# Down-projection steps of the mixture: first-stage matmul layout, the PSUM-to-SBUF regrouping copies, and the split of the staging work over three engines

A Trainium2 kernel in raw Bass, reviewed for correctness before it was run.

## The reference

~~~python
import numpy as np
import jax
import jax.numpy as jnp
def _softmax(x, axis=-1):
    return jax.nn.softmax(x, axis=axis)
def _gelu(x):
    return jax.nn.gelu(x, approximate=True)
def _silu(x):
    return jax.nn.silu(x)
def _sigmoid(x):
    return jax.nn.sigmoid(x)
def _layernorm(x, axis=-1, eps=1e-05):
    m = jnp.mean(x, axis=axis, keepdims=True)
    v = jnp.var(x, axis=axis, keepdims=True)
    return (x - m) / jnp.sqrt(v + eps)
def _scatter_add(tgt, idx, src, axis=0):
    return tgt.at[idx].add(src)
def _segment_sum(src, seg, n):
    return jax.ops.segment_sum(src, seg, n)
kernel_name = 'mk_perceiver_d1_seqx_r2_bea2ff'
def setup_inputs(seed: int=0):
    np.random.seed(seed)
    _w = jnp.asarray
    def _rec_inputs():
        import jax
        import jax.numpy as jnp
        _rk = jax.random.key(seed)
        x = 7.22e-05 + 1 * jax.random.normal(jax.random.fold_in(_rk, 1), (32, 64, 512), jnp.float32)
        _lenS = 64 - jax.random.randint(jax.random.fold_in(_rk, 7), (32,), 0, max(1, 64 // 4) + 1, jnp.int32)
        _lenS2 = 1601 - jax.random.randint(jax.random.fold_in(_rk, 8), (32,), 0, max(1, 1601 // 4) + 1, jnp.int32)
        _ctx_1024P = jax.random.normal(jax.random.fold_in(_rk, 11), (32, 16, 512), jnp.float32)
        _ctx_1024c = jax.random.dirichlet(jax.random.fold_in(_rk, 511), 0.3 * jnp.ones((16,), jnp.float32), (32, 1601))
        _ctx_1024t = jnp.einsum('bsk,bkd->bsd', _ctx_1024c, _ctx_1024P)
        _ctx_1024t = _ctx_1024t * jax.lax.rsqrt(jnp.mean(jnp.square(_ctx_1024t)) + 1e-12) * 0.953939
        ctx_1024 = 4.13588e-05 + 0.999923 * (_ctx_1024t + 0.3 * jax.random.normal(jax.random.fold_in(_rk, 611), (32, 1601, 512), jnp.float32))
        return (x, ctx_1024)
    x, ctx_1024 = _rec_inputs()
    def _L0_xattn_setup():
        import jax, jax.numpy as jnp
        import numpy as np
        B, SQ, SK, D = (4, 1024, 1024, 512)
        key = jax.random.key(seed)
        ks = jax.random.split(key, 8)
        s = 1.0 / np.sqrt(D)
        return {'input_seq': jax.random.normal(ks[0], (B, SQ, D), jnp.float32), 'condition_seq': jax.random.normal(ks[1], (B, SK, D), jnp.float32), 'Wq': jax.random.normal(ks[2], (D, D), jnp.float32) * s, 'bq': jnp.zeros((D,), jnp.float32), 'Wk': jax.random.normal(ks[3], (D, D), jnp.float32) * s, 'bk': jnp.zeros((D,), jnp.float32), 'Wv': jax.random.normal(ks[4], (D, D), jnp.float32) * s, 'bv': jnp.zeros((D,), jnp.float32)}
    _L0_xattn_all = _L0_xattn_setup()
    _L0_xattn_in = {k: v for k, v in _L0_xattn_all.items() if k in ('Wq', 'bq', 'Wk', 'bk', 'Wv', 'bv')}
    del _L0_xattn_all
    def _L0_attn_setup():
        import jax, jax.numpy as jnp
        import numpy as np
        import math
        DIM = 512
        HEADS = 16
        HEAD_DIM = DIM // HEADS
        key = jax.random.key(seed)
        ks = jax.random.split(key, 7)
        b, n = (2, 1024)
        scale = 1.0 / math.sqrt(DIM)
        x = jax.random.normal(ks[0], (b, n, DIM), dtype=jnp.float32)
        Wq = jax.random.normal(ks[1], (DIM, DIM), dtype=jnp.float32) * scale
        Wk = jax.random.normal(ks[2], (DIM, DIM), dtype=jnp.float32) * scale
        Wv = jax.random.normal(ks[3], (DIM, DIM), dtype=jnp.float32) * scale
        Wo = jax.random.normal(ks[4], (DIM, DIM), dtype=jnp.float32) * scale
        bo = jnp.zeros((DIM,), dtype=jnp.float32)
        denom_bias = jnp.zeros((1, HEADS, 1, 1), dtype=jnp.float32)
        return {'x': x, 'Wq': Wq, 'Wk': Wk, 'Wv': Wv, 'Wo': Wo, 'bo': bo, 'denom_bias': denom_bias}
    _L0_attn_all = _L0_attn_setup()
    _L0_attn_in = {k: v for k, v in _L0_attn_all.items() if k in ('Wq', 'Wk', 'Wv', 'Wo', 'bo', 'denom_bias')}
    del _L0_attn_all
    def _L0_ffn_setup():
        import jax, jax.numpy as jnp
        import numpy as np
        D_MODEL = 512
        D1, D2 = (32, 32)
        F1, F2 = (64, 64)
        E = 64
        TOP_K = 2
        def kmoe(x_flat, W_router, A, B, scale, bias, d_in1, d_in2, d_out1, d_out2, top_k):
            logits = x_flat @ W_router.T
            vals, idx = jax.lax.top_k(logits, top_k)
            probs = jax.nn.softmax(vals, axis=-1)
            xs = x_flat.reshape(-1, d_in1, d_in2)
            Ag = A[idx]
            Bg = B[idx]
            Y = jnp.einsum('nkoi,nij,nkpj->nkop', Ag, xs, Bg)
            out = jnp.einsum('nkop,nk->nop', Y, probs).reshape(-1, d_out1 * d_out2)
            return out * scale + bias
        key = jax.random.key(seed)
        ks = jax.random.split(key, 12)
        s = 0.02
        return {'x': jax.random.normal(ks[0], (4, 1024, D_MODEL), dtype=jnp.float32), 'W_up': jax.random.normal(ks[1], (E, D1 * D2), dtype=jnp.float32) * s, 'A_up': jax.random.normal(ks[2], (E, F1, D1), dtype=jnp.float32) * s, 'B_up': jax.random.normal(ks[3], (E, F2, D2), dtype=jnp.float32) * s, 'scale_up': jnp.ones((1,), dtype=jnp.float32), 'bias_up': jnp.zeros((F1 * F2,), dtype=jnp.float32), 'W_down': jax.random.normal(ks[4], (E, F1 * F2), dtype=jnp.float32) * s, 'A_down': jax.random.normal(ks[5], (E, D1, F1), dtype=jnp.float32) * s, 'B_down': jax.random.normal(ks[6], (E, D2, F2), dtype=jnp.float32) * s, 'scale_down': jnp.ones((1,), dtype=jnp.float32), 'bias_down': jnp.zeros((D1 * D2,), dtype=jnp.float32)}
    _L0_ffn_all = _L0_ffn_setup()
    _L0_ffn_in = {k: v for k, v in _L0_ffn_all.items() if k in ('W_up', 'A_up', 'B_up', 'scale_up', 'bias_up', 'W_down', 'A_down', 'B_down', 'scale_down', 'bias_down')}
    del _L0_ffn_all
    return {'x': x, 'ctx_1024': ctx_1024, 'L0_xattn_Wq': _L0_xattn_in['Wq'], 'L0_xattn_bq': _L0_xattn_in['bq'], 'L0_xattn_Wk': _L0_xattn_in['Wk'], 'L0_xattn_bk': _L0_xattn_in['bk'], 'L0_xattn_Wv': _L0_xattn_in['Wv'], 'L0_xattn_bv': _L0_xattn_in['bv'], 'L0_attn_Wq': _L0_attn_in['Wq'], 'L0_attn_Wk': _L0_attn_in['Wk'], 'L0_attn_Wv': _L0_attn_in['Wv'], 'L0_attn_Wo': _L0_attn_in['Wo'], 'L0_attn_bo': _L0_attn_in['bo'], 'L0_attn_denom_bias': _L0_attn_in['denom_bias'], 'L0_ffn_W_up': _L0_ffn_in['W_up'], 'L0_ffn_A_up': _L0_ffn_in['A_up'], 'L0_ffn_B_up': _L0_ffn_in['B_up'], 'L0_ffn_scale_up': _L0_ffn_in['scale_up'], 'L0_ffn_bias_up': _L0_ffn_in['bias_up'], 'L0_ffn_W_down': _L0_ffn_in['W_down'], 'L0_ffn_A_down': _L0_ffn_in['A_down'], 'L0_ffn_B_down': _L0_ffn_in['B_down'], 'L0_ffn_scale_down': _L0_ffn_in['scale_down'], 'L0_ffn_bias_down': _L0_ffn_in['bias_down']}
def reference(x, ctx_1024, L0_xattn_Wq, L0_xattn_bq, L0_xattn_Wk, L0_xattn_bk, L0_xattn_Wv, L0_xattn_bv, L0_attn_Wq, L0_attn_Wk, L0_attn_Wv, L0_attn_Wo, L0_attn_bo, L0_attn_denom_bias, L0_ffn_W_up, L0_ffn_A_up, L0_ffn_B_up, L0_ffn_scale_up, L0_ffn_bias_up, L0_ffn_W_down, L0_ffn_A_down, L0_ffn_B_down, L0_ffn_scale_down, L0_ffn_bias_down):
    import jax
    import jax.numpy as jnp
    def _L0_xattn_ref(input_seq, condition_seq, Wq, bq, Wk, bk, Wv, bv):
        import jax, jax.numpy as jnp
        import numpy as np
        B, SQ, SK, D = (4, 1024, 1024, 512)
        q = jnp.einsum('bsd,ed->bse', input_seq, Wq) + bq
        k = jnp.einsum('btd,ed->bte', condition_seq, Wk) + bk
        v = jnp.einsum('btd,ed->bte', condition_seq, Wv) + bv
        scores = jnp.einsum('bse,bte->bst', q, k)
        attn = jax.nn.softmax(scores, axis=-1)
        attended = jnp.einsum('bst,bte->bse', attn, v)
        return attended
    def _L0_attn_ref(x, Wq, Wk, Wv, Wo, bo, denom_bias):
        import jax, jax.numpy as jnp
        import numpy as np
        import math
        DIM = 512
        HEADS = 16
        HEAD_DIM = DIM // HEADS
        b, n, d = x.shape
        h, hd = (HEADS, HEAD_DIM)
        def split_heads(t):
            return t.reshape(b, n, h, hd).transpose(0, 2, 1, 3)
        q = split_heads(x @ Wq.T)
        k = split_heads(x @ Wk.T)
        v = split_heads(x @ Wv.T)
        sim = jnp.einsum('bhid,bhjd->bhij', q, k) / math.sqrt(hd)
        causal_mask = jnp.triu(jnp.ones((n, n), dtype=bool), k=1)
        neg = -jnp.finfo(sim.dtype).max
        sim = jnp.where(causal_mask, neg, sim)
        sim_max = jnp.max(sim, axis=-1, keepdims=True)
        exp_sim = jnp.exp(sim - sim_max)
        denom = jnp.sum(exp_sim, axis=-1, keepdims=True) + jnp.exp(denom_bias)
        attn = exp_sim / denom
        out = jnp.einsum('bhij,bhjd->bhid', attn, v)
        out = out.transpose(0, 2, 1, 3).reshape(b, n, d)
        return out @ Wo.T + bo
    def _L0_ffn_ref(x, W_up, A_up, B_up, scale_up, bias_up, W_down, A_down, B_down, scale_down, bias_down):
        import jax, jax.numpy as jnp
        import numpy as np
        D_MODEL = 512
        D1, D2 = (32, 32)
        F1, F2 = (64, 64)
        E = 64
        TOP_K = 2
        def kmoe(x_flat, W_router, A, B, scale, bias, d_in1, d_in2, d_out1, d_out2, top_k):
            logits = x_flat @ W_router.T
            vals, idx = jax.lax.top_k(logits, top_k)
            probs = jax.nn.softmax(vals, axis=-1)
            xs = x_flat.reshape(-1, d_in1, d_in2)
            Ag = A[idx]
            Bg = B[idx]
            Y = jnp.einsum('nkoi,nij,nkpj->nkop', Ag, xs, Bg)
            out = jnp.einsum('nkop,nk->nop', Y, probs).reshape(-1, d_out1 * d_out2)
            return out * scale + bias
        orig_shape = x.shape
        x_flat = x.reshape(-1, D1 * D2)
        h = kmoe(x_flat, W_up, A_up, B_up, scale_up, bias_up, D1, D2, F1, F2, TOP_K)
        h = jax.nn.gelu(h, approximate=False)
        y = kmoe(h, W_down, A_down, B_down, scale_down, bias_down, F1, F2, D1, D2, TOP_K)
        return y.reshape(*orig_shape[:-1], D_MODEL)
    x = x + _L0_xattn_ref(_layernorm(x, axis=-1), ctx_1024, L0_xattn_Wq, L0_xattn_bq, L0_xattn_Wk, L0_xattn_bk, L0_xattn_Wv, L0_xattn_bv)
    x = x + _L0_attn_ref(_layernorm(x, axis=-1), L0_attn_Wq, L0_attn_Wk, L0_attn_Wv, L0_attn_Wo, L0_attn_bo, L0_attn_denom_bias)
    x = x + _L0_ffn_ref(_layernorm(x, axis=-1), L0_ffn_W_up, L0_ffn_A_up, L0_ffn_B_up, L0_ffn_scale_up, L0_ffn_bias_up, L0_ffn_W_down, L0_ffn_A_down, L0_ffn_B_down, L0_ffn_scale_down, L0_ffn_bias_down)
    return x
_drawn_inputs = setup_inputs
def setup_inputs(seed=0):
    import zlib
    import numpy as np
    out = dict(_drawn_inputs(seed))
    spreads = {'L0_xattn_bq': (0.0, 0.1),
     'L0_xattn_bk': (0.0, 0.8),
     'L0_xattn_bv': (0.0, 0.1),
     'L0_attn_bo': (0.0, 0.1),
     'L0_attn_denom_bias': (0.0, 0.8),
     'L0_ffn_bias_up': (0.0, 0.8),
     'L0_ffn_bias_down': (0.0, 0.1)}
    factors = {'L0_ffn_W_up': 8.0,
     'L0_ffn_A_up': 8.0,
     'L0_ffn_B_up': 8.0,
     'L0_ffn_W_down': 8.0,
     'L0_ffn_A_down': 8.0,
     'L0_ffn_B_down': 8.0}
    for name, (base, spread) in spreads.items():
        noise = np.random.default_rng([zlib.crc32(name.encode()), seed]).standard_normal(out[name].shape)
        drawn = base * np.exp(spread * noise) if base else spread * noise
        out[name] = jnp.asarray(drawn.astype(out[name].dtype))
    for name, factor in factors.items():
        out[name] = (out[name] * factor).astype(out[name].dtype)
    return out
~~~

## The kernel before

This version passed the check below.

Parts that the change does not touch are left out, as marked.

~~~python
from contextlib import ExitStack
from math import e as EULER, prod
import concourse.bass as bass
from concourse import mybir
F32 = mybir.dt.float32
U32 = mybir.dt.uint32
ALU = mybir.AluOpType
ACT = mybir.ActivationFunctionType
AX = mybir.AxisListType
SPARE = {}
P = 128
SBUF = 53208
SEQS, SEQ, D, CTX = 32, 64, 512, 1601
DC = D // P
QUADS = SEQS // 4
QROWS = 4 * SEQ
EPS = 1e-5
HEADS = 16
HD = D // HEADS
HPC = P // HD
E = 64
D1, F1 = 32, 64
FULL = CTX // P
REST = CTX - FULL * P
RQ = REST // 4
TILES = FULL + 1
MASKED = -3.0e38
def apart(e, spare):
    e.sem_inc(spare[e.engine], 1)
def program(nc, a, out):
    ctx = ExitStack()
    with ctx:
        arena = ctx.enter_context(nc.sbuf_tensor("arena", [P, SBUF], F32))
        ps = ctx.enter_context(nc.psum_tensor("ps", [P, 8, 512], F32))
        def sem(name):
            return ctx.enter_context(nc.semaphore(name))
# ... lines 37 to 81 left out
class Signals:
    CREDIT = 8
# ... lines 84 to 105 left out
GTILES = (7, 6)
SLOTS = 5
RING = 4
STEPS_S = 16
PAIRS = SEQS // 2
# ... lines 111 to 163 left out
def prepare(nc, block, sem, area, spare, temp, ps, a, ident, qbias, halves, slots, qs, s_c, s_qs, s_qd, s_pad, prob_rest, first):
# ... lines 165 to 184 left out
    TB, RB, QB = 4, 5, 6
    SCORES = {4: (2, 3), 5: (2, 3), 6: (3, 3)}
# ... lines 187 to 192 left out
    S = Signals(sem, "pr_", {"dve": ("stat", "mv"), "pool": ("veps", "rstd")}, {"stat": 2, "mv": 2})
# ... lines 194 to 298 left out
    def _(act):
        def transposed(n, par):
            act.wait_ge(s_t, n * 2 + par + 1)
            if n >= 2:
                act.wait_ge(s_q, DC * (n - 1))
            act.copy(lnt[n][:, :, par::2], ps[:, TB, :].rearrange("p (c n) -> p c n", c=DC)).then_inc(s_te, 1)
        def results(n, h):
            act.wait_ge(s_q, n * DC + 2 * h + 2)
# ... lines 307 to 311 left out
        def row_parts(n):
            act.wait_ge(s_r, 2 * n + 1)
            act.copy(parts, ps[:, RB, 0:QROWS]).then_inc(s_re, 1)
        def row_biases(n):
            act.wait_ge(s_r, 2 * n + 2)
# ... lines 317 to 402 left out
def cross(nc, block, sem, zone, area, spare, temp, ps, a, ident, qbias, halves, slots, qs, s_c, s_qs, s_qd, early):
# ... lines 404 to 411 left out
    RAT = FULL * 32
    WIDTH = (RAT + RQ + 1, RAT + RQ, RAT + RQ, RAT + RQ)
    EXPS = 6
    TB, OB, AB = 4, 6, 7
# ... lines 416 to 443 left out
    def greatest(vec, p):
# ... lines 445 to 447 left out
        vec.wait_ge(s_mx, 4 * p + 4)
        vec.tensor_reduce(top, mx, AX.X, ALU.max, negate=True).then_inc(s_top, 1)
        vec.wait_ge(s_top, p + 1)
        if p:
# ... lines 452 to 470 left out
    def _(sp):
# ... lines 472 to 474 left out
        for p in range(PAIRS):
# ... lines 476 to 481 left out
            for k, first in ((2 * p + 5, 0), (2 * p + 6, 7)):
                for part in range(2):
                    if k < 2 * PAIRS:
                        sp.wait_ge(s_pv, TILES * p + min(first + (4, 7)[part], TILES))
                        load_context(sp, a, slots, s_c, k, parts=(part,))
            if p == PAIRS - 3:
# ... lines 488 to 516 left out
    def _(act):
# ... lines 518 to 523 left out
        def attended_out(p):
            act.wait_ge(s_at, p + 1)
            if p:
                act.wait_ge(s_atd, 16 * p)
            act.copy(att_t, ps[:, AB, :].rearrange("p (c n) -> p c n", c=DC)).then_inc(s_ate, 1)
        for p in range(PAIRS):
            if p:
# ... lines 531 to 535 left out
            for g in range(4):
# ... lines 537 to 542 left out
                else:
                    act.copy(probt[:, FULL, :], ps[:, TB + 1, 0:P]).then_inc(s_pte, 1)
        attended_out(PAIRS - 2)
        attended(PAIRS - 1)
# ... lines 547 to 602 left out
def self_attention(nc, block, sem, area, ps, a, ident, halves, tables, early, first):
    ITEMS = 4
# ... lines 605 to 622 left out
    SCALE = HD ** -0.5
    HALVES = (slice(0, D), slice(D, 2 * D))
# ... lines 625 to 627 left out
    S = Signals(sem, "se_", {
# ... lines 629 to 640 left out
    OUT, LAST_OUT = 4, 2
# ... lines 642 to 744 left out
    def _(vec):
# ... lines 746 to 768 left out
        def quad(i, u, more):
            q = i * 2 + u
            for mp in range(2):
# ... lines 772 to 778 left out
                for n in items:
                    done(vec, "sm", q * ITEMS + n + 1)
                    vec.tensor_reduce(nmx[n], sc[n], AX.X, ALU.max, negate=True).then_inc(S["mx"], 1)
                for n in items:
                    done(vec, "mx", q * ITEMS + n + 1)
# ... lines 784 to 833 left out
    def _(act):
# ... lines 835 to 837 left out
        def quad(q, more):
            for par in range(2):
                act.wait_ge(S["lt"], q * 2 + par + 1 + S.CREDIT)
                act.copy(lnt[:, :, par::2], ps[:, par, :].rearrange("p (c n) -> p c n", c=DC))\
                   .then_inc(S["lte"], 1)
            def projected(name, tile, half):
                done(act, name, q * 2 + half + 1)
                act.copy(tile[:, 2 * half:2 * half + 2, :],
                         ps[:, 2 if name == "q" else 3, :].rearrange("p (m n) -> p m n", m=2))\
                   .then_inc(S["qe" if name == "q" else "ke"], 1)
            def exponential(n):
                done(act, "sb", q * ITEMS + n + 1)
# ... lines 850 to 854 left out
            def probs_out(n):
                done(act, "pt", q * ITEMS + n + 1)
                act.copy(pt[n], ps[:, (0, 1, 4)[n], :].rearrange("p (h t) -> p h t", h=HPC)).then_inc(S["pte_a"], 1)
            projected("q", qt, 0)
            projected("k", kt, 0)
# ... lines 860 to 876 left out
            past(act, "pv", q + 1)
            act.copy(aot[:, 0::2, :], ps[:, 6, :].rearrange("p (m n) -> p m n", m=2)).then_inc(S["pve_a"], 1)
            if not more:
                first.one_hot_out(act, "up", 0, 0, 0)
# ... lines 881 to 884 left out
    def _(pe):
# ... lines 886 to 893 left out
        def quad(q, more):
            def project(name, half):
                n, bank = ("swq", 2) if name == "q" else ("swk", 3)
                for m in range(2 * half, 2 * half + 2):
# ... lines 898 to 1035 left out
def mixture_parts(sem, arena, over, area, low, top_area, early, ps, ident, h_at, tables):
    tab_up, tab_dn, wr_up, b_up, scales, iota = (tables[n] for n in ("up", "dn", "wr_up", "b_up", "scales", "iota"))
    T_N = QUADS // 2
    C, R = 4, 32
    STEPS, PIECE = 16, 4
    CREDIT = Signals.CREDIT
    KINDS = ("up", "dn")
    wr_at = over(F1 * E)
    oht_dn = over(2, 4, 2, E)
    ohx_dn = [over(2, 4, P) for _ in range(2)]
# ... lines 1046 to 1049 left out
    x2b, yt = (wr_at[:, u * 4 * D:(u + 1) * 4 * D].rearrange("p (t f) -> p t f", t=2) for u in range(2))
    st_a, st_b, st_h = ([area(512) for _ in range(2)] for _ in range(3))
    tab_st = [area(4, D1) for _ in range(2)]
    hb_at = top_area.at
    xft = top_area(2, 8, P)
    ohx_up, oht_up = top_area(2, 4, P), top_area(2, 4, 2, E)
    xt = top_area(2, R, D1)
    x3s = top_area(2, 2 * D)
    oht = {"up": oht_up, "dn": oht_dn}
    ohx_dn += [over(2, 4, P), area(2, 4, P)]
    mid = [area(512) for _ in range(2)]
    part = area(2, P)
    fold = area(E)
    lg = {k: area(2, E) for k in KINDS}
# ... lines 1064 to 1066 left out
    euler = area(2)
    h = h_at.rearrange("p (q j n) -> p q j n", q=PIECE, j=F1)
    hb = arena[:, hb_at:hb_at + 64 * P].rearrange("p (q j n) -> p q j n", q=PIECE, j=F1)
    h_of = [hb, h, hb, h]
    up = [f.rearrange("p (m r o) -> p m r o", m=4, r=R) for f in fac]
    dn = [f.rearrange("p (m n x) -> p m n x", m=2, n=STEPS) for f in fac]
    ohx_b = ohx_up[:, 1].rearrange("p (t k) (c d r) -> p k d t c r", k=2, d=2, c=2)
    ohx_d = ohx_dn[0]
    ohx_k = ohx_d[:, 1].rearrange("p (t k) n -> p k t n", k=2)
    ROW_BANKS = (2, 3, 6, 7)
    BY_ACT = ((0, 2, 4, 6), (0, 2, 4, 6, 7))
    s_x3, s_out = early.s_x3, early.s_out
    s_wr, s_x2, s_end, s_hd = sem("mo_wr"), sem("mo_x2"), sem("mo_end"), sem("mo_hd")
    s_h = [sem(f"mo_h{u}") for u in range(2)]
    s_xf, s_lgu, s_lgd, s_lgb = sem("mo_xf"), sem("mo_lgu"), sem("mo_lgd"), sem("mo_lgb")
    s_oh = {k: sem("mo_oh" + k) for k in KINDS}
    s_gu, s_gd = sem("mo_gu"), [sem(f"mo_gd{v}") for v in range(2)]
    s_s1, s_s2 = sem("mo_s1"), sem("mo_s2")
    s_xfe, s_gelu, s_stx = sem("mo_xfe"), sem("mo_gelu"), sem("mo_stx")
    s_me = sem("mo_me")
    s_fold, s_xt, s_part, s_bias = sem("mo_fold"), sem("mo_xt"), sem("mo_part"), sem("mo_bias")
    s_lge, s_best, s_df = sem("mo_lge"), sem("mo_best"), sem("mo_df")
    s_soft, s_yt, s_res, s_sth, s_ye = sem("mo_soft"), sem("mo_yt"), sem("mo_res"), sem("mo_sth"), sem("mo_ye")
    s_ohr, s_ohp = {k: sem("mo_ohr" + k) for k in KINDS}, {k: sem("mo_ohp" + k) for k in KINDS}
    s_geu = [sem(f"mo_geu{e}") for e in range(2)]
    s_ged = [[sem(f"mo_ged{v}{e}") for e in range(2)] for v in range(2)]
    s_ohe = {k: [sem(f"mo_ohe{k}{e}") for e in range(2)] for k in KINDS}
    s_ts, s_ex, s_oc = sem("mo_ts"), sem("mo_ex"), sem("mo_oc")
    s_sta, s_stb = sem("mo_sta"), sem("mo_stb")
    UP = STEPS * T_N
    def gathered_up(v, q, hf):
        dst = fac[v].rearrange("p (m o) -> p m o", o=F1)[:, :, 32 * hf + 4 * q:32 * hf + 4 * q + 4]
        return dst, ps[:, 4 * v + hf, :].rearrange("p (o m) -> p m o", o=4)
    def gathered_dn(v, g):
        dst = fac[v].rearrange("p (m o f) -> p m o f", o=D1 // 2, f=2)[:, :, 2 * g:2 * g + 2, :]
        b = 2 * (g % 4)
        return dst, ps[:, b:b + 2, :].rearrange("p f (o m) -> p m o f", o=2)
    def unit_done(v, g, T):
        act = g in BY_ACT[v]
        mine = [u for u in range(8) if (u in BY_ACT[v]) == act]
        return s_ged[v][0 if act else 1], len(mine) * T + mine.index(g) + 1
    def all_units(e, v, T):
        n = len(BY_ACT[v])
        e.wait_ge(s_ged[v][0], n * T + n)
        e.wait_ge(s_ged[v][1], (8 - n) * T + 8 - n)
    def four(tile):
        return tile.rearrange("p (m x) -> p m x", m=4)
    def two(tile):
        return tile.rearrange("p (m x) -> p m x", m=2)
    def rows_of(n):
        return slice(2 * n, 2 * n + 2)
    def in_piece(n):
        return n // PIECE, slice(8 * (n % PIECE), 8 * (n % PIECE) + 8)
    def choice(k, i):
        if k == "up":
            return (0, 1, 2, 4)[i], (1, 2, 3, 5)[i]
        return (3, 5, 6, 7)[i], (4, 6, 8, 9)[i]
    def logits(vec, k, i, bank):
        if k == "up":
            vec.wait_ge(s_lgu, i + 1)
        else:
            vec.wait_ge(s_lgb, i + 1)
        vec.tensor_copy(lg[k], ps[:, bank, 0:2 * E].rearrange("p (t e) -> p t e", t=2)).then_inc(s_lge, 1)
# ... lines 1130 to 1165 left out
    def transposed(vec, T, t):
# ... lines 1167 to 1169 left out
        vec.transpose(xt[:, t, :, :].rearrange("p r j -> p j r"),
                      x3s[:, t, :].rearrange("n (i j) -> n j i", j=D1)).then_inc(s_xt, 1)
    def one_hot_out(e, k, i, part, bank):
        e.wait_ge(s_oh[k], 2 * i + 2 - part)
        dst = (ohx_up if k == "up" else ohx_dn[i])[:, part]
        src = ps[:, bank, :].rearrange("p (m n) -> p m n", m=4)
        if part:
            e.tensor_copy(dst, src).then_inc(s_ohe[k][1], 1)
        else:
            e.copy(dst, src).then_inc(s_ohe[k][0], 1)
    def fold_of(vec):
        vec.tensor_tensor(fold, ident[:, 0:E], ident[:, E:2 * E], ALU.add).then_inc(s_fold, 1)
# ... lines 1182 to 1236 left out
    f.oht = oht
    f.mid = mid
    f.part = part
    f.fold = fold
    f.lg = lg
# ... lines 1242 to 1250 left out
    f.hb = hb
    f.h_of = h_of
    f.up = up
    f.dn = dn
# ... lines 1255 to 1262 left out
    f.s_hd = s_hd
    f.s_h = s_h
    f.s_xf = s_xf
    f.s_lgu = s_lgu
    f.s_lgd = s_lgd
    f.s_lgb = s_lgb
    f.s_oh = s_oh
    f.s_gu = s_gu
    f.s_gd = s_gd
    f.s_s1 = s_s1
    f.s_s2 = s_s2
    f.s_xfe = s_xfe
    f.s_gelu = s_gelu
    f.s_stx = s_stx
    f.s_me = s_me
    f.s_fold = s_fold
    f.s_xt = s_xt
    f.s_part = s_part
    f.s_bias = s_bias
    f.s_lge = s_lge
    f.s_best = s_best
    f.s_df = s_df
    f.s_soft = s_soft
    f.s_yt = s_yt
    f.s_res = s_res
    f.s_sth = s_sth
    f.s_ye = s_ye
    f.s_ohr = s_ohr
# ... lines 1291 to 1298 left out
    f.s_stb = s_stb
    f.UP = UP
    f.gathered_up = gathered_up
    f.gathered_dn = gathered_dn
    f.unit_done = unit_done
    f.all_units = all_units
    f.four = four
    f.two = two
    f.rows_of = rows_of
    f.in_piece = in_piece
    f.choice = choice
    f.logits = logits
# ... lines 1311 to 1325 left out
def mixture(nc, block, arena, early, ps, a, first, rest, out):
# ... lines 1327 to 1331 left out
    T_N = first.T_N
    C = first.C
    R = first.R
    STEPS = first.STEPS
    PIECE = first.PIECE
    CREDIT = first.CREDIT
# ... lines 1338 to 1341 left out
    yt = first.yt
    st_a = first.st_a
    st_b = first.st_b
    st_h = first.st_h
    tab_st = first.tab_st
    ohx_up = first.ohx_up
    xt = first.xt
    x3s = first.x3s
    mid = first.mid
    part = first.part
    fold = first.fold
    diff = first.diff
    ex = first.ex
    euler = first.euler
    h = first.h
    h_of = first.h_of
    up = first.up
    dn = first.dn
# ... lines 1360 to 1362 left out
    ROW_BANKS = first.ROW_BANKS
    BY_ACT = first.BY_ACT
    s_wr = first.s_wr
    s_x2 = first.s_x2
    s_end = first.s_end
    s_hd = first.s_hd
    s_h = first.s_h
    s_xf = first.s_xf
    s_lgd = first.s_lgd
    s_lgb = first.s_lgb
    s_gu = first.s_gu
    s_gd = first.s_gd
    s_s1 = first.s_s1
    s_s2 = first.s_s2
    s_gelu = first.s_gelu
    s_stx = first.s_stx
    s_me = first.s_me
    s_fold = first.s_fold
    s_xt = first.s_xt
    s_part = first.s_part
    s_bias = first.s_bias
    s_lge = first.s_lge
    s_df = first.s_df
    s_soft = first.s_soft
    s_yt = first.s_yt
    s_res = first.s_res
    s_sth = first.s_sth
    s_ye = first.s_ye
    s_geu = first.s_geu
# ... lines 1392 to 1398 left out
    UP = first.UP
# ... lines 1400 to 1403 left out
    four = first.four
    two = first.two
    rows_of = first.rows_of
    in_piece = first.in_piece
    choice = first.choice
    logits = first.logits
    greatest = first.greatest
    difference = first.difference
    index = first.index
    index_out = first.index_out
    one_hot = first.one_hot
    weights_of = first.weights_of
    weigh = first.weigh
    transposed = first.transposed
    one_hot_out = first.one_hot_out
    rows_out = first.rows_out
    rows = first.rows
    logits_up = first.logits_up
    transpose_choices = first.transpose_choices
    @block.sync
    def _(sp):
        x3_d, x2_d = a["x3"], a["x2"]
        out_v = out.rearrange("(q n r) d -> q n (r d)", q=QUADS, r=2)
        def load_h(T, q):
            sp.dma_start(h_of[T][:, q].rearrange("p j n -> p (j n)"), a["h"][T, q, :, :]).then_inc(s_h[T % 2], 16)
        def store_out(T):
            for t in range(2):
                sp.wait_ge(s_res, 2 * T + t + 1)
                sp.dma_start(out_v[2 * T + t, :, :], x2b[:, t, :]).then_inc(s_end, 16)
            sp.wait_ge(s_end, 32 * T + 32)
        def load_x2(T):
            for t in range(2):
                sp.dma_start(x2b[:, t, :], x2_d[2 * T + t, :, :]).then_inc(s_x2, 16)
        for T in range(T_N):
# ... lines 1438 to 1442 left out
            for q in range(4):
                sp.wait_ge(s_gelu, STEPS * T + PIECE * (q + 1))
                sp.dma_start(a["h"][T, q, :, :], h[:, q].rearrange("p j n -> p (j n)")).then_inc(s_hd, 16)
            if T == 0:
                rest.store_rows(sp)
                sp.wait_ge(s_out, QUADS * 32)
                for t in range(2):
                    sp.dma_start(wr_dn[t * F1:(t + 1) * F1, :, :], a["wr_dn"]).then_inc(s_wr, 16)
        sp.wait_ge(s_stx, STEPS * T_N)
        for q in range(4):
            load_h(0, q)
        sp.wait_ge(s_hd, 16 * 4 * T_N)
        sp.wait_ge(s_lgd, T_N)
        load_x2(0)
        for q in range(4):
            load_h(1, q)
        for T in range(T_N):
            if T:
                store_out(T - 1)
                load_x2(T)
            if T + 2 < T_N:
                for q in range(4):
                    sp.wait_ge(s_sth, STEPS * T + PIECE * (q + 1))
                    load_h(T + 2, q)
        store_out(T_N - 1)
    @block.gpsimd
    def _(pool):
        def exponential(k, i):
            m, _ = choice(k, i)
            pool.wait_ge(s_df, m + 1)
            if i:
                pool.wait_ge(s_soft, 3 * choice(k, i - 1)[0] + 3)
            pool.tensor_tensor(ex[k], euler, diff[k], ALU.pow).then_inc(s_ex, 1)
        def stage_table(T, q):
            for v in range(2):
                if T or q:
                    pool.wait_ge(s_gu, 16 * T + 2 * (q - 1) + v + 1)
                pool.tensor_copy(tab_st[v], tab_up[v][:, 4 * q:4 * q + 4, :]).then_inc(s_ts, 1)
        def stage_a(T, n):
# ... lines 1482 to 1484 left out
            if T or n >= 2:
                pool.wait_ge(s_s1, STEPS * T + n - 1)
            pool.tensor_copy(four(st_a[n % 2]), up[0][:, :, rows_of(n), :].rearrange("p m r o -> p m (r o)"))\
                .then_inc(s_sta, 1)
        def stage_b(T, n):
            if n == 0:
                for e in range(2):
                    pool.wait_ge(s_geu[e], 16 * T + 16 + CREDIT)
            if T or n >= 2:
                pool.wait_ge(s_s2, STEPS * T + n - 1)
            pool.tensor_copy(four(st_b[n % 2]), up[1][:, :, rows_of(n), :].rearrange("p m r o -> p m (r o)"))\
                .then_inc(s_stb, 1)
        def stage_b_dn(T, n):
            if n == 0:
                all_units(pool, 1, T)
            pool.wait_ge(s_s2, UP + STEPS * T + n - 1)
            pool.tensor_copy(two(st_b[n % 2]), dn[1][:, :, n, :]).then_inc(s_stb, 1)
        def next_choices(T):
            for v in range(2):
                pool.wait_ge(s_gd[v], 8 * T)
                pool.wait_ge(s_ohe["dn"][v], T + 1 + CREDIT)
            for v in range(2):
                pool.tensor_copy(ohx_d[:, v], ohx_dn[T][:, v]).then_inc(s_oc, 1)
        pool.wait_ge(early.s_t, 14 * 16)
        pool.memset(euler, EULER).then_inc(s_fold, 1)
        stage_table(0, 0)
        pool.wait_ge(s_fold, 2)
        exponential("up", 0)
        for T in range(T_N):
            for q in range(1, 8):
# ... lines 1515 to 1518 left out
                stage_b(T, n)
                if n + 2 < STEPS:
                    stage_a(T, n + 2)
                if n == 6 and T + 1 < T_N:
                    exponential("up", T + 1)
                if n == 10 and T:
                    exponential("dn", T - 1)
                if n == 8 and T == 0:
                    rest.rstd(pool)
            if T + 1 < T_N:
                stage_table(T + 1, 0)
        for T in range(T_N):
            for n in range(STEPS):
                stage_b_dn(T, n)
                if T == 0 and n == 10:
                    exponential("dn", T_N - 1)
                if T + 1 < T_N and n == 4:
                    next_choices(T + 1)
    @block.vector
    def _(vec):
        def parts(count, bank):
            vec.wait_ge(s_lgd, count)
            vec.tensor_copy(part, ps[:, bank:bank + 2, 0:P]).then_inc(s_part, 1)
        def gather_out(T, q, v):
            if T and q == 0:
                vec.wait_ge((s_sta, s_stb)[v], STEPS * T)
            vec.wait_ge(s_gu, 16 * T + 2 * q + v + 1)
            dst, src = gathered_up(v, q, 1)
            vec.tensor_copy(dst, src).then_inc(s_geu[1], 1)
        def bias(T, n):
            q, at = in_piece(n)
            if T and n == 0:
                vec.wait_ge(s_hd, 64 * T)
                vec.wait_ge(s_lgd, T)
            vec.wait_ge(s_s2, STEPS * T + n + 1)
            b = 4 + 2 * (n % 2)
            vec.scalar_tensor_tensor(
                h[:, q, :, at].rearrange("p j g -> p g j"),
                ps[:, b:b + 2, :].rearrange("p b (g x) -> p (b g) x", x=2 * F1)[:, :, 0:F1], scales[:, 0:1],
                b_up.unsqueeze(1).to_broadcast([P, 8, F1]), ALU.mult, ALU.add).then_inc(s_bias, 1)
        def gather_out_dn(T, v, g):
            if g == 1:
                vec.wait_ge((s_sta, s_stb)[v], UP + STEPS * T)
            vec.wait_ge(s_gd[v], 8 * T + g + 1)
            dst, src = gathered_dn(v, g)
            vec.tensor_copy(dst, src).then_inc(s_ged[v][1], 1)
        def stage_h(T, n):
            q, at = in_piece(n)
            if n == 0:
                vec.wait_ge(s_h[T % 2], 64 * (T // 2 + 1))
            vec.wait_ge(s_s1, UP + STEPS * T + n - 1)
            vec.tensor_copy(st_h[n % 2].rearrange("p (g j) -> p j g", g=8), h_of[T][:, q, :, at]).then_inc(s_sth, 1)
        def y_out(T, n):
            vec.wait_ge(s_s2, UP + STEPS * T + n + 1)
            if T and n == 0:
                vec.wait_ge(s_yt, 2 * T)
            vec.tensor_copy(y[:, :, rows_of(n), :].rearrange("p t r b -> p t (r b)"),
                            ps[:, 4 + n % 2, 0:P].rearrange("p (t x) -> p t x", t=2)).then_inc(s_ye, 1)
        def results_back(T, t):
            vec.wait_ge(s_ye, STEPS * T + STEPS + CREDIT)
            if T:
                vec.wait_ge(s_res, 2 * T)
            vec.transpose(yt[:, t, :].rearrange("n (o p) -> n p o", p=D1),
                          y[:, t, :, :].rearrange("q r p -> q p r")).then_inc(s_yt, 1)
        def residual(T, t):
            vec.wait_ge(s_x2, 32 * T + 32)
            vec.wait_ge(s_yt, 2 * T + t + 1)
            vec.scalar_tensor_tensor(x2b[:, t, :], yt[:, t, :], scales[:, 1:2], x2b[:, t, :],
                                     ALU.mult, ALU.add).then_inc(s_res, 1)
        vec.sem_inc(s_geu[1], CREDIT)
        vec.sem_inc(s_bias, CREDIT)
        vec.sem_inc(s_ye, CREDIT)
        vec.sem_inc(s_ohe["dn"][1], CREDIT)
        for T in range(T_N):
            if T:
                transposed(vec, T, 0)
            for q in range(8):
                for v in range(2):
                    gather_out(T, q, v)
                if T and q == 2:
                    transposed(vec, T, 1)
                if T == 0:
                    if q == 0:
                        rest.with_attended(vec, 1)
                    if q == 2:
# ... lines 1604 to 1608 left out
            if T + 1 < T_N:
                logits(vec, "up", T + 1, 4)
            else:
                vec.sem_inc(s_lge, 1)
            if T:
                logits(vec, "dn", T - 1, 5)
# ... lines 1615 to 1657 left out
        for T in range(T_N):
            for v in range(2):
                for g in range(8):
                    if g not in BY_ACT[v]:
                        gather_out_dn(T, v, g)
                    if v == 0 and g in (3, 7) and T:
                        results_back(T - 1, g // 7)
                    if v == 1 and g == 1:
                        stage_h(T, 0)
                        stage_h(T, 1)
            if T == 0:
                parts(T_N, 6)
                logits(vec, "dn", T_N - 1, 6)
            for n in range(STEPS):
                if n + 2 < STEPS:
                    stage_h(T, n + 2)
                y_out(T, n)
                if T and n in (3, 5):
                    residual(T - 1, n // 5)
                if T == 0:
                    if n == 7:
                        greatest(vec, "dn", T_N - 1)
                        difference(vec, "dn", T_N - 1)
                    if n == 8:
                        index(vec, "dn", T_N - 1, 0)
                        index(vec, "dn", T_N - 1, 1)
                        index_out(vec, "dn", T_N - 1)
# ... lines 1685 to 1697 left out
    def _(act):
        def gather_out(T, q, v):
            if T and q == 0:
                act.wait_ge((s_sta, s_stb)[v], STEPS * T)
            act.wait_ge(s_gu, 16 * T + 2 * q + v + 1)
            dst, src = gathered_up(v, q, 0)
            act.copy(dst, src).then_inc(s_geu[0], 1)
        def stage_x(T, n):
            if n == 0:
                act.wait_ge(s_xt, 2 * T + 2)
            if T or n >= 2:
                act.wait_ge(s_s1, STEPS * T + n - 1)
            act.copy(st_h[n % 2][:, 0:P].rearrange("p (t x) -> p t x", t=2),
                     xt[:, :, rows_of(n), :].rearrange("p t r j -> p t (r j)")).then_inc(s_stx, 1)
        def mid_out(n):
            u = n % 2
            act.wait_ge(s_s1, n + 1)
            if n >= 2:
                act.wait_ge(s_s2, n - 1)
            act.copy(mid[u].rearrange("p (b x) -> p b x", b=2), ps[:, 2 * u:2 * u + 2, 0:256]).then_inc(s_me, 1)
        def gelu(T, n):
            q, at = in_piece(n)
            act.wait_ge(s_bias, STEPS * T + n + 1 + CREDIT)
            act.activation(h[:, q, :, at], h[:, q, :, at], ACT.Gelu).then_inc(s_gelu, 1)
        def gather_out_dn(T, v, g):
            if g == 0:
                act.wait_ge((s_sta, s_stb)[v], UP + STEPS * T)
            act.wait_ge(s_gd[v], 8 * T + g + 1)
            dst, src = gathered_dn(v, g)
            act.copy(dst, src).then_inc(s_ged[v][0], 1)
        def stage_a_dn(T, n):
            if n == 0:
                all_units(act, 0, T)
            act.wait_ge(s_s1, UP + STEPS * T + n - 1)
            act.copy(two(st_a[n % 2]), dn[0][:, :, n, :]).then_inc(s_sta, 1)
        act.sem_inc(s_geu[0], CREDIT)
        act.sem_inc(s_me, CREDIT)
        act.sem_inc(s_ohe["dn"][0], CREDIT)
        for T in range(T_N):
            for q in range(8):
# ... lines 1738 to 1744 left out
            for n in range(0, STEPS, 2):
                for b in range(2):
                    mid_out(STEPS * T + n + b)
                    if n + 2 < STEPS:
                        stage_x(T, n + b + 2)
# ... lines 1750 to 1753 left out
            if T + 1 < T_N:
                one_hot_out(act, "up", T + 1, 0, 2)
            gelu(T, STEPS - 1)
            if T:
                one_hot_out(act, "dn", T - 1, 0, 6)
        for T in range(T_N):
            for v in range(2):
                for g in BY_ACT[v]:
                    gather_out_dn(T, v, g)
                    if v == 1 and g in (2, 4):
                        stage_a_dn(T, g // 4)
            for n in range(STEPS):
                mid_out(UP + STEPS * T + n)
                if n + 2 < STEPS:
                    stage_a_dn(T, n + 2)
            if T == 0:
                one_hot_out(act, "dn", T_N - 1, 0, 6)
    @block.tensor
    def _(pe):
        def logits_dn(bank):
            for p in range(F1):
                for t in range(2):
                    r = slice(t * F1, (t + 1) * F1)
                    half = p % 2
                    last = pe.matmul(ps[half * E:(half + 1) * E, bank + t, 0:P], wr_dn[r, p, :], h[r, :, p, :],
                                     start=p < 2, stop=p >= F1 - 2)
            last.then_inc(s_lgd, 1)
        def fold_dn(count, bank):
            pe.wait_ge(s_part, count)
            for t in range(2):
                last = pe.matmul(ps[:, bank, t * E:(t + 1) * E], part[:, t, :], fold, start=True, stop=True)
            last.then_inc(s_lgb, 1)
        def gather_up(v, g):
# ... lines 1787 to 1790 left out
            for o in range(4):
                for c in range(C):
                    for hf in range(2):
                        r = slice(hf * E, (hf + 1) * E)
                        x = ohx_up[r, 0, :, c * R:(c + 1) * R] if v == 0 else ohx_b[r, c % 2, c // 2]
                        last = pe.matmul(ps[c * R:(c + 1) * R, 4 * v + hf, o * P:(o + 1) * P],
                                         tab_st[v][r, o, :], x, start=True, stop=True)
            last.then_inc(s_gu, 1)
        def first_up(n, u):
            pe.wait_ge(s_sta, n + 1)
            pe.wait_ge(s_stx, n + 1)
            pe.wait_ge(s_me, n - 1 + CREDIT)
            apart(pe, SPARE)
            xs = st_h[u][:, 0:P].rearrange("p (m j) -> p m j", m=4)
            for m in range(4):
                for c in range(C):
                    rows_c = slice(c * R, (c + 1) * R)
                    for k in range(2):
                        q = 2 * (c % 2) + k
                        last = pe.matmul(ps[q * R:(q + 1) * R, 2 * u + c // 2, m * F1:(m + 1) * F1], xs[rows_c, m, :],
                                         four(st_a[u])[rows_c, m // 2 * 2 + k, m % 2 * F1:(m % 2 + 1) * F1],
                                         start=True, stop=True)
            last.then_inc(s_s1, 1)
        def second_up(n, u):
            pe.wait_ge(s_me, n + 1 + CREDIT)
            pe.wait_ge(s_stb, n + 1)
            pe.wait_ge(s_bias, n - 1 + CREDIT)
            apart(pe, SPARE)
            for c in range(2):
                for r in range(2):
                    for d in range(2):
                        rows_d = slice(d * F1, (d + 1) * F1)
                        for t in range(2):
                            at = (4 * c + 2 * t + r) * F1
                            to = (2 * c + r) * 2 * F1
                            last = pe.matmul(ps[t * F1:(t + 1) * F1, 4 + 2 * u + d, to:to + F1],
                                             mid[u][rows_d, at:at + F1],
                                             four(st_b[u])[rows_d, 2 * t + c, r * F1:(r + 1) * F1], start=True, stop=True)
            last.then_inc(s_s2, 1)
        def first_dn(n, u):
            pe.wait_ge(s_sta, n + 1 + UP)
            pe.wait_ge(s_sth, n + 1)
            pe.wait_ge(s_me, n - 1 + UP + CREDIT)
            apart(pe, SPARE)
            for g in range(8):
                for t in range(2):
                    rows_t = slice(t * F1, (t + 1) * F1)
                    for k in range(2):
                        last = pe.matmul(ps[k * F1:(k + 1) * F1, 2 * u + t, g * D1:(g + 1) * D1],
                                         st_h[u][rows_t, g * F1:(g + 1) * F1],
                                         two(st_a[u])[rows_t, k, g * D1:(g + 1) * D1], start=True, stop=True)
            last.then_inc(s_s1, 1)
        def unit_out(v, g, T):
            done, first = unit_done(v, g, 0)
            pe.wait_ge(done, T * (len(BY_ACT[v]) if g in BY_ACT[v] else 8 - len(BY_ACT[v])) + first)
            apart(pe, SPARE)
        def gather_dn(T):
            for v in range(2):
                apart(pe, SPARE)
                for g in range(8):
                    if v == 0 and g == 2:
                        pe.wait_ge(s_ye, T * STEPS + CREDIT)
                        apart(pe, SPARE)
                    if v or g >= 4:
                        unit_out(*divmod(8 * v + g - 4, 8), T)
                    for o in range(2 * g, 2 * g + 2):
                        for t in range(2):
                            for hf in range(2):
                                r = slice(hf * E, (hf + 1) * E)
                                x = ohx_d[r, 0, 2 * t:2 * t + 2, :].rearrange("p k n -> p (k n)") if v == 0 else ohx_k[r, t]
                                last = pe.matmul(ps[t * E:(t + 1) * E, 2 * (g % 4) + hf, o % 2 * 2 * P:(o % 2 + 1) * 2 * P],
                                                 tab_dn[v][r, o, :], x, start=True, stop=True)
                    last.then_inc(s_gd[v], 1)
                    if v == 1 and g >= 6:
                        unit_out(1, g - 2, T)
                        first_dn(T * STEPS + g - 6, g - 6)
        def second_dn(n, u):
            pe.wait_ge(s_me, n + 1 + UP + CREDIT)
            pe.wait_ge(s_stb, n + 1 + UP)
            pe.wait_ge(s_ye, n - 1 + CREDIT)
            apart(pe, SPARE)
            for t in range(2):
                for r in range(2):
                    for c in range(C):
                        g = 4 * (c % 2) + 2 * (c // 2) + r
                        at = (8 * t + g) * D1
                        last = pe.matmul(ps[c * R:(c + 1) * R, 4 + u, (2 * t + r) * D1:(2 * t + r + 1) * D1],
                                         mid[u][:, at:at + D1], two(st_b[u])[:, t, g * D1:(g + 1) * D1],
                                         start=True, stop=True)
            last.then_inc(s_s2, 1)
        def steps_up(T):
            with pe.Fori(T * 8, T * 8 + 8) as i:
# ... lines 1883 to 1948 left out
_IN = ["x", "ctx", "wq", "wk", "bq", "bk", "bv", "xwv", "swq", "swk", "swv", "swo", "bo", "db",
       "wr_up", "wr_dn", "a_up", "b_up_f", "a_dn", "b_dn_f", "iota", "b_up", "b_dn", "s_up", "s_dn"]
def kernel(x, ctx_1024, L0_xattn_Wq, L0_xattn_bq, L0_xattn_Wk, L0_xattn_bk, L0_xattn_Wv, L0_xattn_bv,
# ... lines 1952 to 1974 left out
    for name in _IN:
        v = np.ascontiguousarray(laid[name])
        arrays[name] = v
        a[name] = nc.dram_tensor(name, v.shape, mybir.dt.from_np(v.dtype), kind="ExternalInput").ap()
    a["q"] = nc.dram_tensor("q_n", (SEQS // 2, 32, DC, 4, P), F32, kind="Internal").ap()
    a["at"] = nc.dram_tensor("at_n", (QUADS, P, DC, QROWS), F32, kind="Internal").ap()
    a["h"] = nc.dram_tensor("h_n", (QUADS // 2, 4, P, F1 * 32), F32, kind="Internal").ap()
    for name in ("x2", "x3"):
        a[name] = nc.dram_tensor(name + "_n", (QUADS, P, 2 * D), F32, kind="Internal").ap()
    out = nc.dram_tensor("out", (SEQS * SEQ, D), F32, kind="ExternalOutput").ap()
# ... lines 1985 to 1988 left out
~~~

## The change

The down phase of the mixture should issue half as many first-stage matmuls, by streaming both choices `k` through one load of `st_h` and placing odd and even `g` in different partition halves of PSUM. The copy into `mid` restores the old layout and is shared: ScalarE takes partitions 0-63 and VectorE takes 64-127. To pay for VectorE's new work, GpSimd stages half of `h` for every step after the first two of each pass. The new semaphores `s_md` and `s_shp` carry the added orderings.

~~~diff
--- before.py
+++ after.py
@@ -1083,8 +1083,9 @@
     s_gu, s_gd = sem("mo_gu"), [sem(f"mo_gd{v}") for v in range(2)]
     s_s1, s_s2 = sem("mo_s1"), sem("mo_s2")
     s_xfe, s_gelu, s_stx = sem("mo_xfe"), sem("mo_gelu"), sem("mo_stx")
     s_me = sem("mo_me")
+    s_md, s_shp = sem("mo_md"), sem("mo_shp")
     s_fold, s_xt, s_part, s_bias = sem("mo_fold"), sem("mo_xt"), sem("mo_part"), sem("mo_bias")
     s_lge, s_best, s_df = sem("mo_lge"), sem("mo_best"), sem("mo_df")
     s_soft, s_yt, s_res, s_sth, s_ye = sem("mo_soft"), sem("mo_yt"), sem("mo_res"), sem("mo_sth"), sem("mo_ye")
     s_ohr, s_ohp = {k: sem("mo_ohr" + k) for k in KINDS}, {k: sem("mo_ohp" + k) for k in KINDS}
@@ -1273,9 +1274,9 @@
     f.s_s2 = s_s2
     f.s_xfe = s_xfe
     f.s_gelu = s_gelu
     f.s_stx = s_stx
-    f.s_me = s_me
+    f.s_me, f.s_md, f.s_shp = s_me, s_md, s_shp
     f.s_fold = s_fold
     f.s_xt = s_xt
     f.s_part = s_part
     f.s_bias = s_bias
@@ -1375,9 +1376,9 @@
     s_s1 = first.s_s1
     s_s2 = first.s_s2
     s_gelu = first.s_gelu
     s_stx = first.s_stx
-    s_me = first.s_me
+    s_me, s_md, s_shp = first.s_me, first.s_md, first.s_shp
     s_fold = first.s_fold
     s_xt = first.s_xt
     s_part = first.s_part
     s_bias = first.s_bias
@@ -1419,8 +1420,18 @@
     rows_out = first.rows_out
     rows = first.rows
     logits_up = first.logits_up
     transpose_choices = first.transpose_choices
+    def regrouped(n, k):
+        u = n % 2
+        def of(e):
+            src = ps[e * F1:(e + 1) * F1, 2 * u:2 * u + 2, 0:256].rearrange("p t (g k x) -> p t g k x", g=4, k=2)
+            dst = mid[u][k * F1:(k + 1) * F1, :].rearrange("p (t g e x) -> p t g e x", t=2, g=4, e=2)
+            return dst[:, :, :, e, :], src[:, :, :, k, :]
+        return of
+    def staged_h(T, n, part):
+        q, at = in_piece(n)
+        return (st_h[n % 2].rearrange("p (g j) -> p j g", g=8)[:, part, :], h_of[T][:, q, part, at])
     @block.sync
     def _(sp):
         x3_d, x2_d = a["x3"], a["x2"]
         out_v = out.rearrange("(q n r) d -> q n (r d)", q=QUADS, r=2)
@@ -1462,8 +1473,9 @@
                 load_x2(T)
             if T + 2 < T_N:
                 for q in range(4):
                     sp.wait_ge(s_sth, STEPS * T + PIECE * (q + 1))
+                    sp.wait_ge(s_shp, STEPS * T + PIECE * (q + 1))
                     load_h(T + 2, q)
         store_out(T_N - 1)
     @block.gpsimd
     def _(pool):
@@ -1498,8 +1510,12 @@
             if n == 0:
                 all_units(pool, 1, T)
             pool.wait_ge(s_s2, UP + STEPS * T + n - 1)
             pool.tensor_copy(two(st_b[n % 2]), dn[1][:, :, n, :]).then_inc(s_stb, 1)
+        def stage_h(T, n):
+            pool.wait_ge(s_h[T % 2], 64 * (T // 2 + 1))
+            pool.wait_ge(s_s1, UP + STEPS * T + n - 1)
+            pool.tensor_copy(*staged_h(T, n, slice(F1 // 2, F1))).then_inc(s_shp, 1)
         def next_choices(T):
             for v in range(2):
                 pool.wait_ge(s_gd[v], 8 * T)
                 pool.wait_ge(s_ohe["dn"][v], T + 1 + CREDIT)
@@ -1527,10 +1543,13 @@
                     rest.rstd(pool)
             if T + 1 < T_N:
                 stage_table(T + 1, 0)
         for T in range(T_N):
+            pool.sem_inc(s_shp, 2)
             for n in range(STEPS):
                 stage_b_dn(T, n)
+                if n + 2 < STEPS:
+                    stage_h(T, n + 2)
                 if T == 0 and n == 10:
                     exponential("dn", T_N - 1)
                 if T + 1 < T_N and n == 4:
                     next_choices(T + 1)
@@ -1562,13 +1581,19 @@
             vec.wait_ge(s_gd[v], 8 * T + g + 1)
             dst, src = gathered_dn(v, g)
             vec.tensor_copy(dst, src).then_inc(s_ged[v][1], 1)
         def stage_h(T, n):
-            q, at = in_piece(n)
             if n == 0:
                 vec.wait_ge(s_h[T % 2], 64 * (T // 2 + 1))
             vec.wait_ge(s_s1, UP + STEPS * T + n - 1)
-            vec.tensor_copy(st_h[n % 2].rearrange("p (g j) -> p j g", g=8), h_of[T][:, q, :, at]).then_inc(s_sth, 1)
+            part = slice(0, F1 if n < 2 else F1 // 2)
+            vec.tensor_copy(*staged_h(T, n, part)).then_inc(s_sth, 1)
+        def mid_out(T, n):
+            vec.wait_ge(s_s1, UP + STEPS * T + n + 1)
+            vec.wait_ge(s_s2, UP + STEPS * T + n - 1)
+            for k in range(2):
+                last = vec.tensor_copy(*regrouped(n, k)(1))
+            last.then_inc(s_md, 1)
         def y_out(T, n):
             vec.wait_ge(s_s2, UP + STEPS * T + n + 1)
             if T and n == 0:
                 vec.wait_ge(s_yt, 2 * T)
@@ -1587,8 +1612,9 @@
                                      ALU.mult, ALU.add).then_inc(s_res, 1)
         vec.sem_inc(s_geu[1], CREDIT)
         vec.sem_inc(s_bias, CREDIT)
         vec.sem_inc(s_ye, CREDIT)
+        vec.sem_inc(s_md, CREDIT)
         vec.sem_inc(s_ohe["dn"][1], CREDIT)
         for T in range(T_N):
             if T:
                 transposed(vec, T, 0)
@@ -1668,8 +1694,9 @@
             if T == 0:
                 parts(T_N, 6)
                 logits(vec, "dn", T_N - 1, 6)
             for n in range(STEPS):
+                mid_out(T, n)
                 if n + 2 < STEPS:
                     stage_h(T, n + 2)
                 y_out(T, n)
                 if T and n in (3, 5):
@@ -1714,8 +1741,14 @@
             act.wait_ge(s_s1, n + 1)
             if n >= 2:
                 act.wait_ge(s_s2, n - 1)
             act.copy(mid[u].rearrange("p (b x) -> p b x", b=2), ps[:, 2 * u:2 * u + 2, 0:256]).then_inc(s_me, 1)
+        def mid_out_dn(n):
+            act.wait_ge(s_s1, n + 1)
+            act.wait_ge(s_s2, n - 1)
+            for k in range(2):
+                last = act.copy(*regrouped(n, k)(0))
+            last.then_inc(s_me, 1)
         def gelu(T, n):
             q, at = in_piece(n)
             act.wait_ge(s_bias, STEPS * T + n + 1 + CREDIT)
             act.activation(h[:, q, :, at], h[:, q, :, at], ACT.Gelu).then_inc(s_gelu, 1)
@@ -1762,9 +1795,9 @@
                     gather_out_dn(T, v, g)
                     if v == 1 and g in (2, 4):
                         stage_a_dn(T, g // 4)
             for n in range(STEPS):
-                mid_out(UP + STEPS * T + n)
+                mid_out_dn(UP + STEPS * T + n)
                 if n + 2 < STEPS:
                     stage_a_dn(T, n + 2)
             if T == 0:
                 one_hot_out(act, "dn", T_N - 1, 0, 6)
@@ -1829,17 +1862,19 @@
             last.then_inc(s_s2, 1)
         def first_dn(n, u):
             pe.wait_ge(s_sta, n + 1 + UP)
             pe.wait_ge(s_sth, n + 1)
+            pe.wait_ge(s_shp, n + 1)
             pe.wait_ge(s_me, n - 1 + UP + CREDIT)
+            pe.wait_ge(s_md, n - 1 + CREDIT)
             apart(pe, SPARE)
             for g in range(8):
                 for t in range(2):
                     rows_t = slice(t * F1, (t + 1) * F1)
-                    for k in range(2):
-                        last = pe.matmul(ps[k * F1:(k + 1) * F1, 2 * u + t, g * D1:(g + 1) * D1],
-                                         st_h[u][rows_t, g * F1:(g + 1) * F1],
-                                         two(st_a[u])[rows_t, k, g * D1:(g + 1) * D1], start=True, stop=True)
+                    half, at = g % 2, g // 2 * 2 * D1
+                    last = pe.matmul(ps[half * F1:(half + 1) * F1, 2 * u + t, at:at + 2 * D1],
+                                     st_h[u][rows_t, g * F1:(g + 1) * F1],
+                                     two(st_a[u])[rows_t, :, g * D1:(g + 1) * D1], start=True, stop=True)
             last.then_inc(s_s1, 1)
         def unit_out(v, g, T):
             done, first = unit_done(v, g, 0)
             pe.wait_ge(done, T * (len(BY_ACT[v]) if g in BY_ACT[v] else 8 - len(BY_ACT[v])) + first)
@@ -1865,8 +1900,9 @@
                         unit_out(1, g - 2, T)
                         first_dn(T * STEPS + g - 6, g - 6)
         def second_dn(n, u):
             pe.wait_ge(s_me, n + 1 + UP + CREDIT)
+            pe.wait_ge(s_md, n + 1 + CREDIT)
             pe.wait_ge(s_stb, n + 1 + UP)
             pe.wait_ge(s_ye, n - 1 + CREDIT)
             apart(pe, SPARE)
             for t in range(2):
~~~

## The check

The check is the build for the chip, then a run in the instruction-level simulator with its race detector on. The run must end, and the outputs must be finite and agree with the reference within bounds. The ways it can end:

A. it passes
B. a data race: two accesses to the same memory (SBUF, PSUM or DRAM) that nothing orders, a PSUM bank conflict among them
C. a semaphore race: a wait that different increments can meet, or an increment or clear that is not ordered with a wait and can change what the wait sees
D. deadlock or hang: instructions wait on each other for ever, whether the build finds the cycle, the simulator stops, or the run times out
E. NaN or inf turns up in an output or on the way
F. wrong values: finite, but they differ from the reference by more than the check allows
G. a read of memory that was never written or still holds another tile's data, or an access out of bounds
H. the build refuses the kernel: no space, an operand or instruction that the hardware rules do not allow, or a check of the builder such as low-precision accumulation
I. the chip stops the program with an error

## The review, before the run

**Layout.**
- `first_dn` now writes row half `g % 2`, bank `2u+t`, column `(g//2)*64 + k*32 + x`. Over g = 0..7 and both k, this fills 256 columns on all 128 partitions, so nothing read later is unwritten.
- `regrouped` sends this to partition half `k`, column `t*256 + (g//2)*64 + e*32 + x`. With `g = 2*(g//2)+e` that is `(8t+g)*32`, exactly what `second_dn` reads.
- The 3-D moving operand `two(st_a[u])[rows_t, :, ...]` into a flat output has a precedent in `ohx_k[r, t]`.
- Row tile `t` still always goes with bank `2u+t`, so two row tiles never share a bank. Every matmul is its own start/stop group.
- The copies shift partitions by 64 at aligned starts, with three free dimensions. No two-input VectorE instruction is involved.

**PSUM banks.** ACT reads partitions 0-63 and DVE reads 64-127 of the same two banks at the same time. The Trainium skill's PSUM page says different 32-partition quadrants of one bank may be accessed together. This is safe unless the detector works by whole bank.

PE reuses the banks after `s_me >= n-1+UP+CREDIT` and `s_md >= n-1+CREDIT`, which means both copies of step n-2 are done. The next `gather_dn` follows `second_dn(16T+15)`, which waited for both copies.

**mid.** The two engines write interleaved, disjoint columns. Both wait for `s_s2` at `UP+16T+n-1`, so `second_dn(n-2)` has finished. At T=0, n=0 this is UP-1, which frees `mid[0]` from `second_up(62)`. Only the second of each pair of copies increments, so this rests on in-order completion within ACT and within DVE.

**st_h and h.**
- VectorE writes j 0-31 and GpSimd j 32-63; for n < 2 VectorE writes all 64. Both wait for `first_dn(n-2)`.
- `first_dn` waits for `s_sth` and `s_shp` at n+1.
- The reload of `h_of` waits for both counts at `16T+4(q+1)`.
- GpSimd waits for `s_h` itself before reading.

**Counts.** `s_md` is 8 + 16 per pass, against waits of n+7 and n+9. `s_shp` is 2 + 14 = 16 per pass, against n+1. Both match over four passes.

**Deadlock.** Pool's `stage_h(n+2)` needs `first_dn(n)`, which needs only Pool work from iteration n-2. It stands before `exponential` and `next_choices` of its own iteration, so those cannot hold it up; they stand ahead of the `stage_h` of later iterations.

VectorE's `mid_out(0,0)` now follows `parts` and `logits`, so the hidden PE order must put `fold_dn` before `second_dn(0)`. The old code already needed it before `first_dn(2)`, and placing it ahead of the step loop is the natural order.

**Least trusted place:** `pool.sem_inc(s_shp, 2)` at the head of every pass. At T=0 it precedes all other increments. At T=1 it follows `stage_h(0,15)`, whose completion brings the count from 15 to 16.

Pool never waits for that completion. The last wait before the `sem_inc` is `s_s2 >= UP+14`, which proves only `second_dn(13)` and therefore `stage_b_dn(13)`. PE's wait for 16 before `first_dn(15)`, and SP's wait for 16 before `load_h(2,3)`, could then be met by 15+2 if the standalone increment overtakes the copy.

The skill's PSUM page warns that a sequencer-only increment follows dispatch, not completion, of earlier engine work. Earlier uses in the mixture on a semaphore that something waits for sit at the start of an engine's section, except `vec.sem_inc(s_lge, 1)`, whose predecessors VectorE appears to have waited for. No line closes this. The outcome turns on whether the detector treats Pool's increments as program-ordered. In simulated timing the copy should finish first, since two more Pool copies and a wait lie between, so values should be right.

Numerics are unchanged: the same products in fp32, with copies only.

Chances: A 46%, B 13%, C 28%, D 6%, E 1%, F 2%, G 1%, H 2%, I 1%.

Forecast: A

## The result

The version failed with a semaphore race.

~~~text
SemaphoreRace: Pool (I-8322) increments semaphore 182:mo_shp from 16 to 18 and is not ordered after SP (I-7774)'s wait for it >= 16, which can be met by Pool (I-8317) (incremented it to 16) and also by this update: on hardware the wait may pass after either.
~~~

## The repair

A later version passed the same check. Against the failing version:

~~~diff
--- before.py
+++ after.py
@@ -1538,19 +1538,20 @@
                 if n == 6 and T + 1 < T_N:
                     exponential("up", T + 1)
                 if n == 10 and T:
                     exponential("dn", T - 1)
                 if n == 8 and T == 0:
                     rest.rstd(pool)
             if T + 1 < T_N:
                 stage_table(T + 1, 0)
         for T in range(T_N):
-            pool.sem_inc(s_shp, 2)
+            stage_h(T, 0)
+            stage_h(T, 1)
             for n in range(STEPS):
                 stage_b_dn(T, n)
                 if n + 2 < STEPS:
                     stage_h(T, n + 2)
                 if T == 0 and n == 10:
                     exponential("dn", T_N - 1)
                 if T + 1 < T_N and n == 4:
                     next_choices(T + 1)
     @block.vector
@@ -1579,19 +1580,19 @@
             if g == 1:
                 vec.wait_ge((s_sta, s_stb)[v], UP + STEPS * T)
             vec.wait_ge(s_gd[v], 8 * T + g + 1)
             dst, src = gathered_dn(v, g)
             vec.tensor_copy(dst, src).then_inc(s_ged[v][1], 1)
         def stage_h(T, n):
             if n == 0:
                 vec.wait_ge(s_h[T % 2], 64 * (T // 2 + 1))
             vec.wait_ge(s_s1, UP + STEPS * T + n - 1)
-            part = slice(0, F1 if n < 2 else F1 // 2)
+            part = slice(0, F1 // 2)
             vec.tensor_copy(*staged_h(T, n, part)).then_inc(s_sth, 1)
         def mid_out(T, n):
             vec.wait_ge(s_s1, UP + STEPS * T + n + 1)
             vec.wait_ge(s_s2, UP + STEPS * T + n - 1)
             for k in range(2):
                 last = vec.tensor_copy(*regrouped(n, k)(1))
             last.then_inc(s_md, 1)
         def y_out(T, n):
             vec.wait_ge(s_s2, UP + STEPS * T + n + 1)
~~~

## Which parts matter

Each of these was run through the same check:

- only the part of the repair at lines 1547 to 1547 (from `pool.sem_inc(s_shp, 2)`) of the failing version: failed with a data race ("RaceCondition: Single-core race (core 0) / WRITE(arena) without proper synchronization with prior op WRITE(arena) which is Pool instruction #311, but this WRITE is only synchronized with Pool instructions through #310. / Prior Instruction I-8238 :  PL TensorCopy wait:S[mo_s1]>=63 out=[dt.float32@arena_set+40756:[[53208, 128], [1, 32], [64, 8]]] in=[dt.float32@arena_set+46040:[[53208, 128], [32, 32], [1, 8]]]  update:S[mo_shp]++1")
- only the part of the repair at lines 1588 to 1588 (from `part = slice(0, F1 if n < 2 else F1 // 2)`) of the failing version: failed with a semaphore race, as before

## Why

**The lines.** At the head of every pass GpSimd executes `pool.sem_inc(s_shp, 2)`, in place of the two staging steps that VectorE still does at full width. The other increments of `s_shp` come from GpSimd's copies in `stage_h`: `.then_inc(s_shp, 1)`.

**The count.**
- In pass T = 0 the standalone increment takes `s_shp` from 0 to 2. The copies for n = 2..15 then raise it by 14, so `stage_h(0, 15)` brings it to 16.
- At the head of T = 1 the standalone increment takes it from 16 to 18. This is the tool's I-8322, and the copy that reached 16 is I-8317.
- SP's wait is `sp.wait_ge(s_shp, STEPS * T + PIECE * (q + 1))` with T = 0, q = 3, which is 16. It guards `load_h(2, 3)`.

**What does not order them.** Between the copy for n = 15 and the `sem_inc`, GpSimd runs only `stage_b_dn(0, 14)` and `stage_b_dn(0, 15)`. Their waits are on `s_s2`, the last for UP+14. None of these waits is on the copy's own completion or on SP having passed its wait. The copy could be ordered indirectly, if PE runs `first_dn(15)`, which waits for 16, before `second_dn(13)`; PE's order is in lines left out, and even that would not order SP's wait.

Unless PE's order closes that gap, with 15 counted and the copy still in flight the `sem_inc` would give 17. SP's wait for 16 would then pass without the count it was written for. `h_of[0]` and `h_of[2]` are both `hb`, so `load_h(2, 3)` would overwrite the piece which that copy reads. SP's companion wait on `s_sth` counts VectorE's half only.

The head of T = 2 has the same shape: 32 to 34 against SP's wait for 32.

**The repair.** `stage_h(T, 0)` and `stage_h(T, 1)` replace the `sem_inc`. GpSimd still adds 16 per pass, but each increment now belongs to a copy on one engine. The count can pass 16 only through a later copy of that queue. The Trainium skill's GPSIMD page says an instruction completes when all eight cores have finished, and its TensorE page gives each core a strict FIFO. A later copy's count therefore implies the earlier copy. On that reading the repair is a cure and does not merely quiet the detector.

The other line, `part = slice(0, F1 // 2)`, does not touch the fault but has to go with the first.
- **First part alone:** two engines write the upper half of `st_h` for n < 2. The run ended in a WRITE/WRITE race whose prior instruction is a GpSimd copy waiting for `mo_s1` >= 63. That is UP-1, hence T = 0, n = 0. The message does not name the other writer; by the code it is VectorE's full-width copy.
- **Second part alone:** the semaphore race stayed.

The run with the first part alone does not show by itself that the semaphore race is gone, since it may have stopped earlier. The full repair's pass shows it.

**Not settled.**
- The repaired increment from 16 to 17 is not visibly ordered after SP's wait either, yet it passes. The detector evidently accepts it. Whether that is because it rides on a copy, or because it is a step of 1 and not 2, no run separates.
- PE also waits for 16, before `first_dn(15)`. The tool names only SP, and the order of PE's steps is in lines left out.

## On a chip

It could do harm, unless PE's left-out order already holds the increment behind the copy: by the Trainium skill's PSUM page a sequencer-only increment follows the dispatch of earlier engine work, not its completion, so SP could reload `h_of` under GpSimd's last staging copy and give wrong values. Two more GpSimd copies and their waits lie between, so the window may be rare or never hit. No chip run was shown.

## The review in hindsight

The review found the right line, `pool.sem_inc(s_shp, 2)`, the right waiter, SP's wait for 16 before `load_h(2,3)`, and the right mechanism, but forecast A.

What went wrong is the weighing, not a fact. The passage on this line ends with: "In simulated timing the copy should finish first, since two more Pool copies and a wait lie between, so values should be right." That answers whether the values come out right. The check also runs a race detector, which asks whether anything orders the two.

The review had already answered that question with "No line closes this". It left open whether increments on Pool count as program-ordered, and gave the benefit of the doubt. The comparison that could have tipped it stood in its own text. The other standalone increments it knew of were at block starts, or followed work VectorE appeared to have waited for. This one followed a copy whose completion GpSimd had not waited for, on a semaphore with a live waiter at exactly that value.

Its line "Both match over four passes" was correct, but it compared totals and not which instruction supplies each value.

## What to carry to other kernels

When a standalone semaphore increment stands in for work another engine does, look at every trip after the first. Ask whether a waiter may still be waiting for the value that the previous trip's last copy supplies. Matching totals do not answer this; name the instruction that brings the count to each awaited value, and the line that keeps the bare increment behind that instruction or behind the wait. Attaching every increment to the copy it counts removed the race here, and the work had to be split again so that two engines did not write the same columns.
